# A change to a kernel

A Trainium2 kernel in raw Bass. Each change is traced through the code before it is run; then its result is given, and at the end why.

## The inputs

From the reference program:

~~~python
kernel_name = 'mk_vit_tower_d2_tok_img512_r4_66d335'
~~~

The reference program's inputs, by name, type and shape:

~~~text
x: float32 [8, 32, 32, 29]
L0_tok_W: float32 [29, 128]
L0_attn_Wq: float32 [128, 128]
L0_attn_bq: float32 [128]
L0_attn_Wk: float32 [128, 128]
L0_attn_bk: float32 [128]
L0_attn_Wv: float32 [128, 128]
L0_attn_bv: float32 [128]
L0_attn_Wo: float32 [128, 128]
L0_attn_bo: float32 [128]
L0_attn_gamma: float32 [128]
L0_attn_beta: float32 [128]
L0_ffn_attn_w: float32 [128, 1]
L0_ffn_attn_b: float32 [1]
L0_ffn_gate_w: float32 [128, 8]
L0_ffn_gate_b: float32 [8]
L0_ffn_w1: float32 [8, 128, 512]
L0_ffn_b1: float32 [8, 512]
L0_ffn_w2: float32 [8, 512, 128]
L0_ffn_b2: float32 [8, 128]
L1_attn_W_qkv: float32 [128, 384]
L1_attn_b_qkv: float32 [384]
L1_attn_W_proj: float32 [128, 128]
L1_attn_b_proj: float32 [128]
L1_ffn_Wr: float32 [128, 8]
L1_ffn_W1: float32 [8, 128, 512]
L1_ffn_b1: float32 [8, 512]
L1_ffn_W2: float32 [8, 512, 128]
L1_ffn_b2: float32 [8, 128]
~~~

## The kernel

This version passes the check below. Parts that the changes do not touch are left out, as marked.

~~~python
from contextlib import ExitStack
import concourse.bass as bass
from concourse import mybir
F32 = mybir.dt.float32
F32R = mybir.dt.float32r
BF16 = mybir.dt.bfloat16
I32 = mybir.dt.int32
U32 = mybir.dt.uint32
ALU = mybir.AluOpType
ACT = mybir.ActivationFunctionType
AX = mybir.AxisListType.X
P = 128
EPS = 1e-5
CH = 512
TPC = CH // P
ROW = P + 2
LIMIT = 60.0
class Tally:
    def __init__(self, start, parity=0):
        self.start, self.count, self.parity = start, 0, parity
    def next(self):
        self.count += 1
        return self.start + self.count
    def buffer(self):
        return (self.parity + self.count + 1) % 2
    def ends(self, count):
        assert self.count == count, (self.count, count)
# ... lines 28 to 30 left out
    def sb(self, name, shape, dt=F32):
        return self.ctx.enter_context(self.nc.sbuf_tensor(f"{self.tag}_{name}", shape, dt))
    def ps(self, name, shape):
        return self.ctx.enter_context(self.nc.psum_tensor(f"{self.tag}_{name}", shape, F32))
    def sem(self, name):
        return self.ctx.enter_context(self.nc.semaphore(f"{self.tag}_{name}"))
def split_f32r(nc, eng, hi, lo, src):
    nc.vector.tensor_copy(hi, src)
    eng.drain()
    return nc.vector.tensor_tensor(lo, src, hi.bitcast(F32), ALU.subtract)
def product(nc, out, w_hi, w_lo, x_hi, x_lo, first=True, last=True):
    nc.tensor.matmul(out, w_lo, x_hi, start=first, stop=False)
    nc.tensor.matmul(out, w_hi, x_lo, start=False, stop=False)
    return nc.tensor.matmul(out, w_hi, x_hi, start=False, stop=last)
def normalise(nc, dve, src, dst, stat, mv, veps, rs, var_done, rs_done, n, tiles=TPC):
    for i in range(tiles):
        nc.vector.bn_stats(stat[:, i, :], src(i))
    dve.drain()
    for i in range(tiles):
        nc.vector.bn_aggr(mv[:, i, :], stat[:, i, :])
    dve.drain()
    nc.vector.tensor_scalar(veps[:, :], mv[:, :, 1], EPS, None, ALU.add).then_inc(var_done, 1)
    dve.wait_ge(rs_done, n)
    for i in range(tiles):
        last = nc.vector.tensor_scalar(dst(i), src(i), mv[:, i, 0:1], rs[:, i:i + 1], ALU.subtract, ALU.mult)
    return last
def moments(nc, dve, src, stat, mv, veps, var_done, tiles=TPC):
    for i in range(tiles):
        nc.vector.bn_stats(stat[:, i, :], src(i))
    dve.drain()
    for i in range(tiles):
        nc.vector.bn_aggr(mv[:, i, :], stat[:, i, :])
    dve.drain()
    nc.vector.tensor_scalar(veps[:, :], mv[:, :, 1], EPS, None, ALU.add).then_inc(var_done, 1)
def standardise(nc, src, dst, mv, rs, tiles=TPC):
    for i in range(tiles):
        last = nc.vector.tensor_scalar(dst(i), src(i), mv[:, i, 0:1], rs[:, i:i + 1], ALU.subtract, ALU.mult)
    return last
def embed_and_attend(nc, H, ident, half, mean1, rstd1, score1, ins, B, S, D, NH):
    DH = D // NH
    T = S // P
    KT = NH
    F = ins["xT"].shape[0]
    CPB = S // CH
# ... lines 75 to 99 left out
    with ExitStack() as ctx:
# ... lines 101 to 111 left out
        bcol = c.sb("bcol", [D, 2])
        brow = c.sb("brow", [P, 5, D])
        nT = [c.sb(f"nT{ch}", [D, CH]) for ch in range(CPB)]
        nT_hi, nT_lo = ([c.sb(f"{n}{ch}", [D, CH], F32R) for ch in range(CPB)] for n in ("nT_hi", "nT_lo"))
        qf = [[c.sb(f"{n}f{ch}", [D, CH]) for ch in range(CPB)] for n in "qk"]
        sq = [[c.sb(f"{n}sq{ch}", [D, CH], BF16) for ch in range(CPB)] for n in "qk"]
# ... lines 118 to 134 left out
        dk = [nc.dram_tensor(f"kparts{p}", [D, 2, 2, HALF], F32).ap() for p in range(2)]
        psS = [c.ps(f"psS{p}", [P, 2, CH]) for p in range(NSC)]
        psO, psA = c.ps("psO", [P, CH]), c.ps("psA", [P, CH])
# ... lines 138 to 149 left out
        def rounds(batch):
            for b in range(B):
                batch(b, b % 2, b > 0, b + 1 < B)
# ... lines 153 to 333 left out
            def scores(b, par, u):
                if u >= UNITS:
                    b, par, u = b + 1, 1 - par, u - UNITS
                if u == 0:
                    pe.wait_ge(stack_in, (b + 1) * STACK)
                    pe.wait_ge(guard_in, (b + 1) * GUARD)
                hp, rest = divmod(u, UPP)
                a, kt = divmod(rest, KT)
                for p in range(2):
                    last = nc.tensor.matmul(psS[score_buffer(u)][:, p, :], ks[par][64 * p:64 * p + KG, kt, hp * P:(hp + 1) * P],
                                            queries(par, hp, p, a), start=True, stop=True)
                last.then_inc(qk_done, 1)
# ... lines 346 to 356 left out
            def turn(pair):
                pe.wait_ge(o_evac, pair + 2)
                for i in range(4):
                    last = nc.tensor.transpose(psA[:, i * P:(i + 1) * P], o_sb[:, i * P:(i + 1) * P], ident[:, :])
                last.then_inc(ht_ps, 1)
# ... lines 362 to 366 left out
            def project(pair):
                pe.wait_ge(ctxT_done, pair + 1)
                for p in range(2):
                    last = nc.tensor.matmul(psA[:, p * P:(p + 1) * P], ctxT[:, p, :], w_raw[:, 3, :], start=True, stop=True)
                last.then_inc(op_done, 1)
# ... lines 372 to 612 left out
def rank(nc, dve, out, more, same, p, lower):
    shape = list(more.shape)
    mine, theirs = p.unsqueeze(3).broadcast_to(shape), p.unsqueeze(2).broadcast_to(shape)
    nc.vector.tensor_tensor(more, theirs, mine, ALU.is_gt)
    nc.vector.tensor_tensor(same, theirs, mine, ALU.is_equal)
    dve.drain()
    nc.vector.tensor_tensor(same, same, lower.unsqueeze(1).broadcast_to(shape), ALU.mult)
    dve.drain()
    nc.vector.tensor_tensor(more, more, same, ALU.add)
    dve.drain()
    return nc.vector.tensor_reduce(out, more, AX, ALU.add)
class Items:
    def __init__(self, R, rounds, per_x, per_w):
        self.R, self.rounds, self.per_x, self.per_w = R, rounds, per_x, per_w
# ... lines 627 to 645 left out
def expert_items(nc, c, block, items, ident, rows, raw1, raw2, rawb1, rawb2, out_func, rows_wait, rows_next, weigh,
                 raw1_in, raw2_in, w1_done, w2_done, x_ps, t_ps, NB, D):
    HID = NB * P
    R = items.R
    x_hi, x_lo = ([c.sb(f"{n}{i}", [D, CH], F32R) for i in range(2)] for n in ("x_hi", "x_lo"))
# ... lines 651 to 658 left out
    psX = c.ps("psX", [P, CH])
    psT = c.ps("psT", [P, CH])
    hi_done, x_done, h_ps, g_done, lo_done, y_ps, y_done, t_read = (c.sem(n) for n in "hi_done x_done h_ps g_done lo_done y_ps y_done t_read".split())
# ... lines 662 to 665 left out
        def hidden(it, k, then=None):
# ... lines 667 to 677 left out
        def first_bits(it, k):
            j = items.x_of(it, k)
            act.wait_ge(x_ps, j + 1)
            nc.scalar.activation(x_hi[xb(it, k)][:, :], psX[:, :], ACT.Copy).then_inc(hi_done, 1)
# ... lines 682 to 751 left out
        def split_x(it, k):
            j, b = items.x_of(it, k), xb(it, k)
            dve.wait_ge(hi_done, j + 1)
            nc.vector.tensor_tensor(x_lo[b][:, :], psX[:, :], x_hi[b][:, :].bitcast(F32), ALU.subtract).then_inc(x_done, 1)
# ... lines 756 to 798 left out
    E = ins["w1"].shape[0]
    T = S // P
    NT = B * T
    K = 2
# ... lines 803 to 805 left out
        attn_b, ones = c.sb("attn_b", [P, 1]), c.sb("ones", [P, P])
# ... lines 807 to 813 left out
        lg, pr = c.sb("lg", [B, E]), c.sb("pr", [B, 1, E])
        nmx, sm, rsm = c.sb("nmx", [B, 1]), c.sb("sm", [B, 1]), c.sb("rsm", [B, 1])
        beats, ties, rk = c.sb("beats", [B, 1, E, E]), c.sb("ties", [B, 1, E, E]), c.sb("rk", [B, 1, E])
        lower = c.sb("lower", [P, E, E])
        places = c.sb("places", [P, 2, K, E])
        sel, val = c.sb("sel", [B, K, E]), c.sb("val", [B, K, E])
# ... lines 820 to 822 left out
        psX, psT = c.ps("psX", [P, CH]), c.ps("psT", [P, CH])
        tab_in, mx_done, pool_done, exp_done, gate_out, gate_in, pe_gate, dve_gate = (c.sem(n) for n in (
            "tab_in mx_done pool_done exp_done gate_out gate_in pe_gate dve_gate").split())
# ... lines 826 to 920 left out
def sequence_experts(nc, H, ident, mean1, rstd1, gate, chosen, ins, B, S, D):
    E, _, HID = ins["w1"].shape
    NB = HID // P
    T = S // P
    CPB = S // CH
    K = 2
    assert NB == 4 and CPB == 2
    with ExitStack() as ctx:
# ... lines 929 to 934 left out
        step, f_done, x_ps, t_ps, w1_done, w2_done = (c.sem(n) for n in "step f_done x_ps t_ps w1_done w2_done".split())
# ... lines 936 to 939 left out
        def _(sp):
            def load(b, r, which):
                e = sp.value_load(chosen[0:1, bass.ds(b * K + r, 1)], min_val=0, max_val=E - 1)
                if which == 1:
                    sp.dma_start(raw1[r][:, :], ins["w1"][bass.ds(e, 1), :, :].rearrange("o d h -> d (o h)")).then_inc(raw1_in[r], 16)
                    sp.dma_start(rawb1[r][:, :], ins["b1"][bass.ds(e, 1), :, :].rearrange("o p n -> p (o n)")).then_inc(raw1_in[r], 16)
                else:
                    sp.dma_start(raw2[r][:, :, :], ins["w2"][bass.ds(e, 1), :, :].rearrange("o (n p) d -> p (o n) d", p=P)).then_inc(raw2_in[r], 16)
                    sp.dma_start(rawb2[r][:, :], ins["b2"][bass.ds(e, 1), :].rearrange("o p -> p o")).then_inc(raw2_in[r], 16)
# ... lines 949 to 951 left out
            with sp.Fori(0, B - 1) as b:
                for r in range(K):
                    for which, done in ((1, w1_done), (2, w2_done)):
                        sp.wait_ge(done, b * K + (r + 1))
                        sp.sem_inc(step, 1)
                        load(b + 1, r, which)
        def rows_wait(pe, it, k):
            pe.wait_ge(f_done, items.x_of(it, k) + 1)
        def rows_next(dve, it, k, does):
            if items.new_x((k + 3) % items.R) and does(3):
                b, k = items.at(it, k, 3)
                j, ch = items.x_of(b, k), k // K
                if not (isinstance(j, int) and j == 0):
                    dve.wait_ge(x_ps, j)
# ... lines 966 to 969 left out
                last.then_inc(f_done, 1)
        def weigh(dve, psT, b, k):
            ch, r = divmod(k, K)
            dve.wait_ge(t_ps, b * items.R + (k + 3))
            out = H[:, bass.ds(b * T + ch * TPC, TPC), :]
            return nc.vector.scalar_tensor_tensor(out, psT[:, :].rearrange("p (i d) -> p i d", d=D), gate[:, bass.ds(b, 1), r], out,
                                                  ALU.mult, ALU.add)
        expert_items(nc, c, block, items, ident, lambda it, k: f, raw1, raw2, rawb1, rawb2, ACT.Gelu, rows_wait, rows_next, weigh,
# ... lines 978 to 984 stand in the diff
    T = S // P
    G = SB // SG
    E = ins["Wr"].shape[1]
# ... lines 988 to 993 stand in the diff
        f, xT = [c.sb(f"f{p}", [P, T, D]) for p in range(2)], c.sb("xT", [D, S])
        x_hi, x_lo = c.sb("x_hi", [D, S], F32R), c.sb("x_lo", [D, S], F32R)
        w_qk, w_v, w_proj, w_r = c.sb("w_qk", [D, 2, D]), c.sb("w_v", [D, D]), c.sb("w_proj", [D, D]), c.sb("w_r", [D, E])
# ... lines 997 to 1003 stand in the diff
        qk = [c.sb(n, [D, S]) for n in ("q", "k")]
        v = c.sb("v", [P, G, D])
        mx, sm = c.sb("mx", [P, G]), c.sb("sm", [P, G])
# ... lines 1007 to 1162 stand in the diff
                        last = nc.tensor.matmul(psS[a * SB:(a + 1) * SB, g * SB:(g + 1) * SB], place(qk[0], g * SG + a), place(qk[1], g * SG + a),
                                                start=True, stop=True)
                last.then_inc(s_ps, 1)
            def attend(b):
# ... lines 1167 to 1173 stand in the diff
                    last.then_inc(o_ps, 1)
# ... lines 1175 to 1253 stand in the diff
                nc.vector.reciprocal(sm[:, :], sm[:, :])
# ... lines 1255 to 1340 stand in the diff
    M = B * S // CH
    with ExitStack() as ctx:
        c = Core(nc, ctx, "g1")
        ones = c.sb("ones", [P, P])
        n_f, n_i = c.sb("n_f", [1, 1, E]), c.sb("n_i", [1, E], I32)
        mark, upto = c.sb("mark", [1, E, M]), c.sb("upto", [1, E, E])
        tiles, ends = c.sb("tiles", [1, 1, E]), c.sb("ends", [1, 1, E])
# ... lines 1348 to 1353 left out
        tab_in, ready, n_ps, counted, done, padded = (c.sem(n) for n in "tab_in ready n_ps counted done padded".split())
        with nc.Block() as block:
            @block.sync
            def _(sp):
                for dst, n in ((upto[:, :, :], "upto"), (steps[:, :, :], "steps"), (number[:, :], "number"), (pad_place[:, :, :], "pad_place")):
                    sp.dma_start(dst, ins[n]).then_inc(tab_in, 16)
                sp.wait_ge(done, 1)
                for e in range(E + 1):
                    first = e * STRIDE if e == E else e * STRIDE + sp.value_load(n_i[0:1, e:e + 1], min_val=0, max_val=B * S)
                    sp.dma_start(queue[bass.ds(first, CH), :].rearrange("(p i) c -> p i c", p=P), pad[:, :, :]).then_inc(padded, 16)
                sp.wait_ge(padded, 16 * (E + 1))
# ... lines 1365 to 1372 stand in the diff
                nc.tensor.matmul(ps[:, 0:E], ones[:, :], counts[:, :], start=True, stop=True).then_inc(n_ps, 1)
            @block.vector
            def _(dve):
                nc.vector.memset(ones[:, :], 1.0).then_inc(ready, 1)
                nc.vector.memset(pad[:, :, :], 0.0)
                dve.drain()
                dve.wait_ge(tab_in, 16 * 4)
# ... lines 1380 to 1413 left out
def token_experts(nc, queue, result, tile_e, tile_row, ident, ins, B, S, D):
    E, _, HID = ins["W1"].shape
    NB = HID // P
    N = tile_e.shape[1]
    assert NB == 4 and N % 4 == 0
    with ExitStack() as ctx:
# ... lines 1420 to 1424 left out
        rows = [c.sb(f"rows{i}", [P, TPC, ROW]) for i in range(2)]
        meta = [c.sb(f"meta{i}", [P, TPC, 2]) for i in range(4)]
        idx = [c.sb(f"idx{i}", [P, TPC], U32) for i in range(2)]
        out = [c.sb(f"out{i}", [P, TPC, D]) for i in range(2)]
        step, x_ps, t_ps, w1_done, w2_done, meta_done, out_ready, waited = (c.sem(n) for n in "step x_ps t_ps w1_done w2_done meta_done out_ready waited".split())
        raw1_in, raw2_in, rows_in, sent = ([c.sem(f"{n}{i}") for i in range(2)] for n in ("raw1_in", "raw2_in", "rows_in", "sent"))
# ... lines 1431 to 1479 left out
        def weigh(dve, psT, it, k):
# ... lines 1481 to 1485 left out
            last = nc.vector.tensor_tensor(out[k % 2][:, :, :], psT[:, :].rearrange("p (i d) -> p i d", d=D),
# ... lines 1487 to 1492 left out
def add_results(nc, H, result, out, B, S, D):
    T = S // P
    with ExitStack() as ctx:
# ... lines 1496 to 1498 left out
        both, summed, stored = c.sem("both"), c.sem("summed"), c.sem("stored")
        with nc.Block() as block:
            def load(eng, k):
                for b in range(B):
                    rows = result[k * B * S + b * S:k * B * S + (b + 1) * S, :]
                    eng.dma_start(y[b][k][:, :, :], rows.rearrange("(t p) d -> p t d", p=P)).then_inc(y_in[b], 16)
            @block.sync
            def _(sp):
# ... lines 1507 to 1512 left out
            def _(act):
                load(act, 1)
            @block.gpsimd
            def _(pool):
# ... lines 1517 to 1520 left out
            def _(dve):
                for b in range(B):
                    dve.wait_ge(both, b + 1)
                    h = H[:, b * T:(b + 1) * T, :]
                    nc.vector.tensor_tensor(h, h, y[b][0][:, :, :], ALU.add).then_inc(summed, 1)
def tower(nc, ins, out):
    B, S, D, NH = 8, 1024, 128, 8
    nc.disable_value_cache = True
    with ExitStack() as ctx:
        c = Core(nc, ctx, "all")
        H = c.sb("H", [P, B * S // P, D])
        ident = c.sb("ident", [P, P])
        half = c.sb("half", [P, 8])
        mean1, rstd1, score1 = (c.sb(n, [P, B * S // P]) for n in ("mean1", "rstd1", "score1"))
        ld = c.sem("ld")
        with nc.Block() as block:
            @block.sync
            def _(sp):
                sp.dma_start(ident[:, :], ins["ident"]).then_inc(ld, 16)
                sp.wait_ge(ld, 16)
            @block.vector
            def _(dve):
                nc.vector.memset(half[:, :], -0.5)
        embed_and_attend(nc, H, ident, half, mean1, rstd1, score1, ins, B, S, D, NH)
        gate, chosen = c.sb("gate", [P, B, 2]), c.sb("chosen", [1, B * 2], I32)
        sequence_gates(nc, H, mean1, rstd1, score1, gate, chosen, ins, B, S, D)
        sequence_experts(nc, H, ident, mean1, rstd1, gate, chosen, ins, B, S, D)
        E = ins["Wr"].shape[1]
        K = 2
        counts = c.sb("counts", [P, E])
        tiles = -(-(K * B * S // CH + E - 1) // 4) * 4
# ... lines 1552 to 1560 stand in the diff
        add_results(nc, H, result, out, B, S, D)
def host(inputs):
    import math
    import numpy as np
    g = {k: np.asarray(v) for k, v in inputs.items()}
    b, h, w, f = g["x"].shape
    S, D = h * w, g["L0_tok_W"].shape[1]
    pos = np.arange(2 * S, dtype=np.float32)[:, None]
# ... lines 1569 to 1577 left out
    E, B = 8, b
# ... lines 1579 to 1590 left out
    CH, K = 512, 2
    M, N = b * S // CH, -(-(K * b * S // CH + 7) // 4) * 4
    a["before"] = np.triu(np.ones((128, 128), np.float32), 1)
    a["base"] = np.tile((np.arange(8) * (b * S + CH)).astype(np.float32), (128, 1, 1))
    a["place_of"] = (np.arange(128)[:, None, None] + np.arange(K)[:, None] * b * S + np.arange(b * S // 128) * 128).astype(np.int32)
    a["upto"] = np.tril(np.ones((8, 8), np.float32))[None]
    a["steps"] = (np.arange(M) * CH).astype(np.float32)[None, None]
    a["number"] = np.arange(N).astype(np.float32)[None]
    a["pad_place"] = np.tile((K * b * S + np.arange(128)).astype(np.int32)[:, None, None], (1, 4, 1))
# ... lines 1600 to 1605 stand in the diff
def kernel(**inputs):
    import numpy as np
    import concourse.bacc as bacc
    from concourse.bass_utils import run_bass_kernel_spmd
    arrays = host(inputs)
    shape = inputs["x"].shape
    S, D = shape[1] * shape[2], inputs["L0_tok_W"].shape[1]
    nc = bacc.Bacc("TRN2", target_bir_lowering=False, num_devices=1)
    ins = {n: nc.dram_tensor(n, a.shape, mybir.dt.from_np(a.dtype), kind="ExternalInput").ap() for n, a in arrays.items()}
# ... lines 1615 to 1618 left out
~~~

## The check

Each version is built for the chip and then run in the instruction-level simulator with its race detector on. The run must end, and the outputs must be finite and agree with the reference within bounds. A version can fail by a data race, a semaphore race, a deadlock, NaN or inf, wrong values, a read of memory that it has not written, or a refusal by the build. The simulator fills memory that was never written with NaN and refuses most reads of bytes that still belong to an earlier tile. The race detector takes semaphore waits and drains, with what follows from them, as order. Queue order serves between TensorE's matmuls and transposes, except in the row-tile case below; on another engine it does not order a compute instruction's write after an earlier compute instruction's read, whatever the distance. It also counts as data races, when nothing orders them, two engines on one PSUM bank and 32-partition quadrant, reads included; two matmuls from different row tiles of one tiling mode into one bank and quadrant; and two Pool instructions in which different Q7 cores both read or both write the same 16 partitions, the cores being counted from each operand's start partition. A wait on an engine's compute instruction covers its earlier compute instructions. Most reads of SBUF or PSUM bytes last written under another tensor's name are refused, padding included.

## Change 1, to the kernel above

~~~diff
--- before.py
+++ after.py
@@ -978,7 +978,7 @@
                      raw1_in, raw2_in, w1_done, w2_done, x_ps, t_ps, NB, D)
 def send_rows(pool, queue, rows, idx, k, T, sent):
     for t in range(T):
-        pool.indirect_dma_start(queue, bass.IndirectOffsetOnAxis(ap=idx[:, k, t:t + 1], axis=0), rows[:, t, :], None).then_inc(sent, 16)
+        pool.indirect_dma_start(queue, bass.IndirectOffsetOnAxis(ap=idx[:, k, t:t + 1], axis=0), rows[:, k, t, :], None).then_inc(sent, 16)
 def block_attention(nc, H, queue, counts, row, idx, sent, ident, half, ins, B, S, D):
     SB = 32
     SG = P // SB
@@ -988,6 +988,8 @@
     CPB = S // CH
     K = 2
     SCALE = float(D // 8) ** -0.5
+    NROW = len(row)
+    HIDE = -3.0e38
     assert S == SB * SB and G == T and CPB == 2
     with ExitStack() as ctx:
         c = Core(nc, ctx, "a1")
@@ -997,7 +999,8 @@
         w_hi, w_lo = c.sb("w_hi", [D, 2, D], F32R), c.sb("w_lo", [D, 2, D], F32R)
         bcol = c.sb("bcol", [D, 3])
         brow, ones = c.sb("brow", [1, CH]), c.sb("ones", [1, P])
-        lower = c.sb("lower", [P, E, E])
+        b_hi, b_lo, ones_r = c.sb("b_hi", [1, CH], F32R), c.sb("b_lo", [1, CH], F32R), c.sb("ones_r", [1, P], F32R)
+        rev = c.sb("rev", [P, 1, E])
         before, all_ones = c.sb("before", [P, P]), c.sb("all_ones", [P, P])
         base = c.sb("base", [P, 1, E])
         place_of = c.sb("place_of", [P, K, B * T], I32)
@@ -1007,156 +1010,169 @@
         sc, pr = c.sb("sc", [P, G, SB]), c.sb("pr", [P, G, SB])
         diag = c.sb("diag", [P, G, P])
         oT, zT = c.sb("oT", [D, S]), c.sb("zT", [D, S])
-        both, sel, pos, vals = (c.sb(n, [P, T, E]) for n in ("both", "sel", "pos", "vals"))
-        slot, newc = c.sb("slot", [P, T]), c.sb("newc", [P, E])
-        stat, mv = c.sb("stat", [P, T, 6]), c.sb("mv", [P, T, 2])
-        veps, rs = c.sb("veps", [P, T]), c.sb("rs", [P, T])
-        lg, el = c.sb("lg", [P, T, E]), c.sb("el", [P, T, E])
-        beats, ties = c.sb("beats", [P, T, E, E]), c.sb("ties", [P, T, E, E])
-        rk, gm, gs = c.sb("rk", [P, T, E]), c.sb("gm", [P, T]), c.sb("gs", [P, T])
+        sel, vals = c.sb("sel", [P, K, T, E]), c.sb("vals", [P, K, T, E])
+        same, left, pos, both = (c.sb(n, [P, T, E]) for n in ("same", "left", "pos", "both"))
+        top, first_, gap, ex, den = c.sb("top", [P, K, T]), c.sb("first", [P, K, T]), c.sb("gap", [P, T]), c.sb("ex", [P, T]), c.sb("den", [P, T])
+        slot, newc = c.sb("slot", [P, K, T]), c.sb("newc", [P, E])
+        norm_x, norm_z = ((c.sb(f"stat_{n}", [P, T, 6]), c.sb(f"mv_{n}", [P, T, 2]), c.sb(f"veps_{n}", [P, T]), c.sb(f"rs_{n}", [P, T]))
+                          for n in "xz")
         psX = [c.ps(f"psX{i}", [P, CH]) for i in range(2)]
         psQ = [c.ps(f"psQ{i}", [P, CH]) for i in range(2)]
         psO = [c.ps(f"psO{i}", [P, CH]) for i in range(2)]
         psS, psR = c.ps("psS", [P, CH]), c.ps("psR", [P, CH])
         SC, TE = G * SB, T * E
-        (w_in, ready, var_done, rs_done, f_done, x_ps, hi_done, x_done, qk_ps, qk_done, v_ps, v_done, s_ps, sub_done, exp_done,
-         diag_done, o_ps, o_done, p_ps, h_done, zn_done, z_ps, z_done, l_ps, lsub_done, lexp_done, row_done, sel_done, pos_ps, slot_done, waited) = (c.sem(n) for n in (
-            "w_in ready var_done rs_done f_done x_ps hi_done x_done qk_ps qk_done v_ps v_done s_ps sub_done exp_done "
-            "diag_done o_ps o_done p_ps h_done zn_done z_ps z_done l_ps lsub_done lexp_done row_done sel_done pos_ps slot_done waited").split())
-        def rounds(eng, iteration):
-            iteration(0, 0, False, True, True)
-            iteration(1, 1, True, True, True)
-            with eng.Fori(1, B // 2 - 1) as it:
-                for i in range(2):
-                    iteration(it * 2 + i, i, True, True, True)
-            iteration(B - 2, 0, True, True, False)
-            iteration(B - 1, 1, True, False, False)
-        def roots_before(b):
-            return 2 + b * 2 if not isinstance(b, int) or b < B - 1 else 2 + (B - 2) * 2 + 1
+        (w_in, cleared, ready, var_x, root_x, var_z, root_z, f_done, x_ps, hi_done, x_done, xt_done, qk_ps, qk_done, v_ps, v_done, s_ps,
+         sub_done, exp_done, diag_done, o_ps, o_done, p_ps, h_done, zn_done, z_ps, z_done, l_ps, gap_done, ex_done, row_done, sel_done,
+         pos_ps, slot_done) = (c.sem(n) for n in (
+            "w_in cleared ready var_x root_x var_z root_z f_done x_ps hi_done x_done xt_done qk_ps qk_done v_ps v_done s_ps "
+            "sub_done exp_done diag_done o_ps o_done p_ps h_done zn_done z_ps z_done l_ps gap_done ex_done row_done sel_done "
+            "pos_ps slot_done").split())
+        W_IN = 16 * 10
         block = ctx.enter_context(nc.Block())
         @block.sync
         def _(sp):
             for dst, n in ((w_qk[:, :, :], "Wqk"), (w_v[:, :], "Wv1"), (w_proj[:, :], "Wproj"), (w_r[:, :], "Wr"),
-                           (bcol[:, :], "b_qkv"), (lower[:, :, :], "lower"), (before[:, :], "before"), (base[:, :, :], "base"),
+                           (bcol[:, :], "b_qkv"), (rev[:, :, :], "rev"), (before[:, :], "before"), (base[:, :, :], "base"),
                            (place_of[:, :, :], "place_of")):
                 sp.dma_start(dst, ins[n]).then_inc(w_in, 16)
             sp.dma_start(brow[:, :].rearrange("o (i d) -> o i d", d=D),
                          ins["b_proj"].rearrange("(o i d) -> o i d", o=1, i=1).broadcast_to([1, TPC, D])).then_inc(w_in, 16)
         @block.gpsimd
         def _(pool):
-            def root(n):
-                pool.wait_ge(var_done, n)
-                nc.gpsimd.tensor_tensor(rs[:, :], veps[:, :], half[:, 0:T], ALU.pow).then_inc(rs_done, 1)
-            def send(n, par, k):
+            def root(norm, var, root_, n):
+                pool.wait_ge(var, n + 1)
+                nc.gpsimd.tensor_tensor(norm[3][:, :], norm[2][:, :], half[:, 0:T], ALU.pow).then_inc(root_, 1)
+            def send(n, lo, hi):
                 pool.wait_ge(slot_done, n + 1)
                 pool.wait_ge(row_done, n + 1)
-                pool.sem_inc(waited, 1)
-                send_rows(pool, queue, row[par][k], idx[par], k, T, sent)
-            def iteration(b, par, z, one, two):
-                sends = not isinstance(b, int) or b >= 2
-                n = roots_before(b)
-                for i in range(2 if two else 1):
-                    if sends and two:
-                        send(b - 2, par, i)
-                    elif sends and not two and i == 0:
-                        send(b - 2, par, 0)
-                        send(b - 2, par, 1)
-                    root(n + (i + 1))
-            for i in range(2):
-                root(i + 1)
-            rounds(pool, iteration)
-            for k in range(K):
-                send(B - 2, 0, k)
+                for i in range(lo, hi):
+                    k, t = divmod(i, T)
+                    pool.indirect_dma_start(queue, bass.IndirectOffsetOnAxis(ap=idx[n % NROW][:, k, t:t + 1], axis=0),
+                                            row[n % NROW][:, k, t, :], None).then_inc(sent[n % NROW], 16)
+            nc.gpsimd.memset(diag[:, :, :], 0.0)
+            nc.gpsimd.memset(all_ones[:, :], 1.0)
+            nc.gpsimd.memset(counts[:, :], 0.0)
+            pool.drain()
+            pool.sem_inc(cleared, 1)
+            root(norm_x, var_x, root_x, 0)
+            root(norm_x, var_x, root_x, 1)
+            for b in range(B):
+                if b >= 2:
+                    send(b - 2, 0, 3)
+                if b + 2 < B:
+                    root(norm_x, var_x, root_x, b + 2)
+                if b >= 2:
+                    send(b - 2, 3, 12)
+                root(norm_z, var_z, root_z, b)
+                if b >= 2:
+                    send(b - 2, 12, 2 * T)
+            send(B - 2, 0, 2 * T)
         @block.scalar
         def _(act):
-            def copy_z(n):
-                if not (isinstance(n, int) and n == 0):
+            def first_bits(n, ch):
+                nc.scalar.activation(x_hi[:, ch * CH:(ch + 1) * CH], xT[:, ch * CH:(ch + 1) * CH], ACT.Copy).then_inc(hi_done, 1)
+            def places(n, ch):
+                act.wait_ge(x_ps, n * CPB + (ch + 1))
+                nc.scalar.activation(xT[:, :].rearrange("d (s i) -> d i s", i=SB)[:, ch * SB // 2:(ch + 1) * SB // 2, :],
+                                     psX[ch][:, :].rearrange("d (i s) -> d i s", s=SB), ACT.Copy).then_inc(xt_done, 1)
+            def copy_z(n, ch):
+                if n and ch == 0:
                     act.wait_ge(l_ps, n)
-                for ch in range(CPB):
-                    act.wait_ge(z_ps, n * CPB + (ch + 1))
-                    nc.scalar.activation(zT[:, ch * CH:(ch + 1) * CH], psX[ch][:, :], ACT.Copy).then_inc(z_done, 1)
-            def copy_x(n):
-                if not (isinstance(n, int) and n == 0):
-                    act.wait_ge(v_ps, n * 2)
-                for ch in range(CPB):
-                    act.wait_ge(x_ps, n * CPB + (ch + 1))
-                    nc.scalar.activation(xT[:, :].rearrange("d (s i) -> d i s", i=SB)[:, ch * SB // 2:(ch + 1) * SB // 2, :],
-                                         psX[ch][:, :].rearrange("d (i s) -> d i s", s=SB), ACT.Copy)
-                    nc.scalar.activation(x_hi[:, ch * CH:(ch + 1) * CH], psX[ch][:, :], ACT.Copy).then_inc(hi_done, 1)
-            def project_read(n):
-                if not (isinstance(n, int) and n == 0):
+                act.wait_ge(z_ps, n * CPB + (ch + 1))
+                nc.scalar.activation(zT[:, ch * CH:(ch + 1) * CH], psQ[ch][:, :], ACT.Copy).then_inc(z_done, 1)
+            def copy_rows(n):
+                act.wait_ge(zn_done, n + 1)
+                nc.scalar.activation(row[n % NROW][:, 1, :, 0:D], row[n % NROW][:, 0, :, 0:D], ACT.Copy).then_inc(row_done, 1)
+            def queries_keys(n, ch):
+                if n and ch == 0:
                     act.wait_ge(s_ps, n)
-                for m in range(4):
-                    act.wait_ge(qk_ps, n * 4 + (m + 1))
-                    ch, i = divmod(m, 2)
-                    nc.scalar.activation(qk[i][:, ch * CH:(ch + 1) * CH], psQ[m % 2][:, :], ACT.Identity, bias=bcol[:, i:i + 1]).then_inc(qk_done, 1)
-                act.wait_ge(o_ps, n * 2 + 1)
+                for i in range(2):
+                    act.wait_ge(qk_ps, n * 4 + (2 * ch + i + 1))
+                    nc.scalar.activation(qk[i][:, ch * CH:(ch + 1) * CH], psQ[i][:, :], ACT.Identity, bias=bcol[:, i:i + 1]).then_inc(qk_done, 1)
+            def values(n):
                 for h in range(2):
                     act.wait_ge(v_ps, n * 2 + (h + 1))
                     nc.scalar.activation(v[:, h * TPC:(h + 1) * TPC, :], psX[h][:, :].rearrange("p (i d) -> p i d", d=D), ACT.Copy).then_inc(v_done, 1)
+            def attended(b):
+                tokens = oT[:, :].rearrange("d (i s) -> d s i", s=SB)
+                if b:
+                    act.wait_ge(p_ps, b * 2)
+                for h in range(2):
+                    act.wait_ge(o_ps, b * 2 + (h + 1))
+                    nc.scalar.activation(tokens[:, h * SB // 2:(h + 1) * SB // 2, :], psO[h][:, :].rearrange("d (s i) -> d s i", i=SB),
+                                         ACT.Identity, bias=bcol[:, 2:3]).then_inc(o_done, 1)
             def route_exp(n):
-                act.wait_ge(lsub_done, n + 1)
-                nc.scalar.activation(el[:, :, :], lg[:, :, :], ACT.Exp).then_inc(lexp_done, 1)
-            def iteration(b, par, z, one, two):
+                act.wait_ge(gap_done, n + 1)
+                nc.scalar.activation(ex[:, :], gap[:, :], ACT.Exp).then_inc(ex_done, 1)
+            act.wait_ge(w_in, W_IN)
+            for ch in range(CPB):
+                places(0, ch)
+            act.drain()
+            for ch in range(CPB):
+                first_bits(0, ch)
+            for ch in range(CPB):
+                queries_keys(0, ch)
+            values(0)
+            for b in range(B):
+                if b + 1 < B:
+                    places(b + 1, 0)
                 act.wait_ge(sub_done, b + 1)
                 nc.scalar.activation(pr[:, :, :], sc[:, :, :], ACT.Exp, scale=SCALE).then_inc(exp_done, 1)
-                if z:
-                    copy_z(b - 1)
-                tokens = oT[:, :].rearrange("d (i s) -> d s i", s=SB)
-                act.wait_ge(p_ps, b * 2 + 1)
-                for h in range(2):
-                    act.wait_ge(o_ps, b * 2 + (h + 2))
-                    nc.scalar.activation(tokens[:, h * SB // 2:(h + 1) * SB // 2, :], psO[h][:, :].rearrange("d (s i) -> d s i", i=SB), ACT.Identity, bias=bcol[:, 2:3]).then_inc(o_done, 1)
-                if one:
-                    copy_x(b + 1)
-                    project_read(b + 1)
-                if z:
+                if b + 1 < B:
+                    places(b + 1, 1)
+                    act.drain()
+                    for ch in range(CPB):
+                        first_bits(b + 1, ch)
+                if b:
+                    for ch in range(CPB):
+                        copy_z(b - 1, ch)
+                if b:
+                    copy_rows(b - 1)
+                attended(b)
+                if b:
                     route_exp(b - 1)
-                copy_rows(b, par)
-            def copy_rows(n, par):
-                act.wait_ge(zn_done, n + 1)
-                nc.scalar.activation(row[par][1][:, :, 0:D], row[par][0][:, :, 0:D], ACT.Copy).then_inc(row_done, 1)
-            act.wait_ge(w_in, 16 * 10)
-            copy_x(0)
-            project_read(0)
-            rounds(act, iteration)
-            copy_z(B - 1)
+                if b + 1 < B:
+                    for ch in range(CPB):
+                        queries_keys(b + 1, ch)
+                    values(b + 1)
+            for ch in range(CPB):
+                copy_z(B - 1, ch)
+            copy_rows(B - 1)
             route_exp(B - 1)
         @block.tensor
         def _(pe):
-            def turn(n, par, free):
+            def turn(n):
                 pe.wait_ge(f_done, n + 1)
                 for ch in range(CPB):
-                    if free is not None:
-                        pe.wait_ge(free[0], free[1] + ch)
+                    if n:
+                        pe.wait_ge(v_done, (n - 1) * 2 + (ch + 1))
                     for i in range(TPC):
-                        last = nc.tensor.transpose(psX[ch][:, i * P:(i + 1) * P], f[par][:, ch * TPC + i, :], ident[:, :])
+                        last = nc.tensor.transpose(psX[ch][:, i * P:(i + 1) * P], f[n % 2][:, ch * TPC + i, :], ident[:, :])
                     last.then_inc(x_ps, 1)
-            def turn_z(n, par):
+            def turn_z(n):
                 pe.wait_ge(zn_done, n + 1)
                 for ch in range(CPB):
                     for i in range(TPC):
-                        last = nc.tensor.transpose(psX[ch][:, i * P:(i + 1) * P], row[par][0][:, ch * TPC + i, 0:D], ident[:, :])
+                        last = nc.tensor.transpose(psQ[ch][:, i * P:(i + 1) * P], row[n % NROW][:, 0, ch * TPC + i, 0:D], ident[:, :])
                     last.then_inc(z_ps, 1)
-            def project(n):
-                first = isinstance(n, int) and n == 0
-                for m in range(4):
-                    ch, i = divmod(m, 2)
-                    pe.wait_ge(x_done, n * CPB + (ch + 1))
-                    if not first or m >= 2:
-                        pe.wait_ge(qk_done, n * 4 + (m - 1))
-                    cols = slice(ch * CH, (ch + 1) * CH)
-                    product(nc, psQ[m % 2][:, :], w_hi[:, i, :], w_lo[:, i, :], x_hi[:, cols], x_lo[:, cols]).then_inc(qk_ps, 1)
+            def project(n, ch):
+                pe.wait_ge(x_done, n * CPB + (ch + 1))
+                cols = slice(ch * CH, (ch + 1) * CH)
+                for i in range(2):
+                    if ch:
+                        pe.wait_ge(qk_done, n * 4 + (i + 1))
+                    product(nc, psQ[i][:, :], w_hi[:, i, :], w_lo[:, i, :], x_hi[:, cols], x_lo[:, cols]).then_inc(qk_ps, 1)
             def place(src, s):
-                return src[:, :].rearrange("d (i s) -> d s i", s=SB)[:, s, :]
+                return src[:, s * SB:(s + 1) * SB]
             def values(n):
+                pe.wait_ge(xt_done, n * CPB + CPB)
                 for g in range(G):
                     last = nc.tensor.matmul(psX[g // TPC][:, g % TPC * D:(g % TPC + 1) * D], xT[:, g * P:(g + 1) * P], w_v[:, :], start=True, stop=True)
                     if g % TPC == TPC - 1:
                         last.then_inc(v_ps, 1)
             def scores(n):
                 pe.wait_ge(qk_done, n * 4 + 4)
-                if not (isinstance(n, int) and n == 0):
+                if n:
                     pe.wait_ge(sub_done, n)
                 for g in range(G):
                     for a in range(SG):
@@ -1167,7 +1183,8 @@
                 pe.wait_ge(diag_done, b + 1)
                 pe.wait_ge(v_done, b * 2 + 2)
                 for h in range(2):
-                    pe.wait_ge(h_done, b * 2 + (h + 1))
+                    if b:
+                        pe.wait_ge(h_done, (b - 1) * 2 + (h + 1))
                     for i in range(TPC):
                         g = h * TPC + i
                         last = nc.tensor.matmul(psO[h][:, i * P:(i + 1) * P], v[:, g, :], diag[:, g, :], start=True, stop=True)
@@ -1175,79 +1192,81 @@
             def output(b):
                 pe.wait_ge(o_done, b * 2 + 2)
                 for h in range(2):
-                    nc.tensor.matmul(psO[h][:, :], ones[:, :], brow[:, :], start=True, stop=False)
+                    nc.tensor.matmul(psO[h][:, :], ones_r[:, :], b_lo[:, :], start=True, stop=False)
+                    nc.tensor.matmul(psO[h][:, :], ones_r[:, :], b_hi[:, :], start=False, stop=False)
                     for i in range(TPC):
                         t = h * TPC + i
                         last = nc.tensor.matmul(psO[h][:, i * P:(i + 1) * P], oT[:, t * P:(t + 1) * P], w_proj[:, :], start=False, stop=(i == TPC - 1))
                     last.then_inc(p_ps, 1)
             def logits(n):
                 pe.wait_ge(z_done, (n + 1) * CPB)
-                if not (isinstance(n, int) and n == 0):
-                    pe.wait_ge(slot_done, n)
+                if n:
+                    pe.wait_ge(sel_done, n)
                 for t in range(T):
                     last = nc.tensor.matmul(psR[:, t * E:(t + 1) * E], zT[:, t * P:(t + 1) * P], w_r[:, :], start=True, stop=True)
                 last.then_inc(l_ps, 1)
             def positions(n):
                 pe.wait_ge(sel_done, n + 1)
+                if n:
+                    pe.wait_ge(slot_done, n)
                 nc.tensor.matmul(psR[:, TE:2 * TE], before[:, :], both[:, :, :], start=True, stop=False)
                 nc.tensor.matmul(psR[:, TE:2 * TE], all_ones[:, :], counts[:, :].unsqueeze(1).broadcast_to([P, T, E]), start=False, stop=False)
                 for d in range(1, T):
                     last = nc.tensor.matmul(psR[:, TE + d * E:2 * TE], all_ones[:, :], both[:, 0:T - d, :], start=False, stop=(d == T - 1))
                 last.then_inc(pos_ps, 1)
-            def iteration(b, par, z, one, two):
-                if z:
-                    pe.wait_ge(v_done, b * 2 + 2)
-                    turn_z(b - 1, 1 - par)
+            pe.wait_ge(ready, 1)
+            pe.wait_ge(cleared, 1)
+            turn(0)
+            for ch in range(CPB):
+                project(0, ch)
+            values(0)
+            scores(0)
+            for b in range(B):
+                if b + 1 < B:
+                    turn(b + 1)
+                if b:
+                    turn_z(b - 1)
+                    logits(b - 1)
                 attend(b)
-                if z:
-                    logits(b - 1)
-                if one:
-                    turn(b + 1, 1 - par, (z_done, b * CPB - (CPB - 1)) if z else (v_done, 1))
+                if b + 1 < B:
+                    project(b + 1, 0)
                 output(b)
-                if one:
-                    project(b + 1)
-                if z:
+                if b:
                     positions(b - 1)
-                if one:
+                if b + 1 < B:
+                    project(b + 1, 1)
                     values(b + 1)
                     scores(b + 1)
-            pe.sem_inc(o_ps, 1)
-            pe.sem_inc(p_ps, 1)
-            pe.wait_ge(ready, 1)
-            turn(0, 0, None)
-            project(0)
-            values(0)
-            scores(0)
-            rounds(pe, iteration)
-            pe.wait_ge(z_done, (B - 1) * CPB)
-            turn_z(B - 1, 1)
+            turn_z(B - 1)
             logits(B - 1)
             positions(B - 1)
         @block.vector
         def _(dve):
-            norms = Tally(0)
-            def normal(n, dst, done, turns):
-                normalise(nc, dve, lambda i: H[:, bass.ds(n * T + i, 1), :], dst, stat, mv, veps, rs, var_done, rs_done,
-                          turns.next(), T).then_inc(done, 1)
-            def normal_x(n, par, turns):
-                normal(n, lambda i: f[par][:, i:i + 1, :], f_done, turns)
-            def normal_z(n, par, turns):
-                if not isinstance(n, int) or n >= 2:
-                    dve.wait_ge(sent, (n - 1) * (16 * K * T))
-                normal(n, lambda i: row[par][0][:, i:i + 1, 0:D], zn_done, turns)
+            def tile(n, i):
+                return H[:, bass.ds(n * T + i, 1), :]
+            def moments_of(n, norm, var):
+                stat, mv, veps, _ = norm
+                moments(nc, dve, lambda i: tile(n, i), stat, mv, veps, var, T)
+            def apply_x(n):
+                dve.wait_ge(root_x, n + 1)
+                standardise(nc, lambda i: tile(n, i), lambda i: f[n % 2][:, i:i + 1, :], norm_x[1], norm_x[3], T).then_inc(f_done, 1)
+            def apply_z(n):
+                dve.wait_ge(root_z, n + 1)
+                if n >= NROW:
+                    dve.wait_ge(sent[n % NROW], n // NROW * (16 * K * T))
+                standardise(nc, lambda i: tile(n, i), lambda i: row[n % NROW][:, 0, i:i + 1, 0:D], norm_z[1], norm_z[3], T).then_inc(zn_done, 1)
             def split_x(n):
-                if not (isinstance(n, int) and n == 0):
-                    dve.wait_ge(v_ps, n * 2)
                 for ch in range(CPB):
                     cols = slice(ch * CH, (ch + 1) * CH)
                     dve.wait_ge(hi_done, n * CPB + (ch + 1))
-                    nc.vector.tensor_tensor(x_lo[:, cols], psX[ch][:, :], x_hi[:, cols].bitcast(F32), ALU.subtract).then_inc(x_done, 1)
-            def attention(b):
+                    nc.vector.tensor_tensor(x_lo[:, cols], xT[:, cols], x_hi[:, cols].bitcast(F32), ALU.subtract).then_inc(x_done, 1)
+            def shift(b):
                 s = psS[:, 0:SC].rearrange("p (g j) -> p g j", j=SB)
                 dve.wait_ge(s_ps, b + 1)
                 nc.vector.tensor_reduce(mx[:, :], s, AX, ALU.max)
                 dve.drain()
                 nc.vector.tensor_tensor(sc[:, :, :], s, mx[:, :].unsqueeze(2).broadcast_to([P, G, SB]), ALU.subtract).then_inc(sub_done, 1)
+            def weights(b):
                 dve.wait_ge(exp_done, b + 1)
                 nc.vector.tensor_reduce(sm[:, :], pr[:, :, :], AX, ALU.add)
                 dve.drain()
@@ -1255,86 +1274,91 @@
                 dve.drain()
                 nc.vector.tensor_tensor(pr[:, :, :], pr[:, :, :], sm[:, :].unsqueeze(2).broadcast_to([P, G, SB]), ALU.mult)
                 dve.drain()
-                dve.wait_ge(o_ps, b * 2 + 1)
+                if b:
+                    dve.wait_ge(o_ps, b * 2)
                 for a in range(SG):
                     rows = slice(a * SB, (a + 1) * SB)
                     last = nc.vector.transpose(diag[rows, :, rows], pr[rows, :, :])
                 last.then_inc(diag_done, 1)
             def add(b):
                 for h in range(2):
-                    dve.wait_ge(p_ps, b * 2 + (h + 2))
+                    dve.wait_ge(p_ps, b * 2 + (h + 1))
                     out = H[:, bass.ds(b * T + h * TPC, TPC), :]
                     nc.vector.tensor_tensor(out, out, psO[h][:, :].rearrange("p (i d) -> p i d", d=D), ALU.add).then_inc(h_done, 1)
+                dve.drain()
             def choose(n):
+                whole = [P, T, E]
+                order = rev[:, :, :].broadcast_to(whole)
+                lg = psR[:, 0:TE].rearrange("p (t e) -> p t e", e=E)
                 dve.wait_ge(l_ps, n + 1)
-                whole = [P, T, E]
-                nc.vector.tensor_copy(lg[:, :, :], psR[:, 0:TE].rearrange("p (t e) -> p t e", e=E))
-                dve.drain()
-                rank(nc, dve, rk[:, :, :], beats[:, :, :, :], ties[:, :, :, :], lg[:, :, :], lower[:, :, :])
-                nc.vector.tensor_reduce(gm[:, :], lg[:, :, :], AX, ALU.max)
-                dve.drain()
-                nc.vector.tensor_tensor(lg[:, :, :], lg[:, :, :], gm[:, :].unsqueeze(2).broadcast_to(whole), ALU.subtract).then_inc(lsub_done, 1)
-                nc.vector.tensor_scalar(both[:, :, :], rk[:, :, :], 2.0, None, ALU.is_lt).then_inc(sel_done, 1)
+                for k, src in ((0, lg), (1, left[:, :, :])):
+                    nc.vector.tensor_reduce(top[:, k, :], src, AX, ALU.max)
+                    dve.drain()
+                    nc.vector.tensor_tensor(same[:, :, :], src, top[:, k, :].unsqueeze(2).broadcast_to(whole), ALU.is_equal)
+                    dve.drain()
+                    nc.vector.tensor_tensor(same[:, :, :], same[:, :, :], order, ALU.mult)
+                    dve.drain()
+                    nc.vector.tensor_reduce(first_[:, k, :], same[:, :, :], AX, ALU.max)
+                    dve.drain()
+                    nc.vector.tensor_tensor(sel[:, k, :, :], order, first_[:, k, :].unsqueeze(2).broadcast_to(whole), ALU.is_equal)
+                    dve.drain()
+                    if k == 0:
+                        nc.vector.scalar_tensor_tensor(left[:, :, :], sel[:, 0, :, :], HIDE, lg, ALU.mult, ALU.add)
+                        dve.drain()
+                nc.vector.tensor_tensor(both[:, :, :], sel[:, 0, :, :], sel[:, 1, :, :], ALU.add).then_inc(sel_done, 1)
+                nc.vector.tensor_tensor(gap[:, :], top[:, 1, :], top[:, 0, :], ALU.subtract).then_inc(gap_done, 1)
                 dve.drain()
                 nc.vector.tensor_reduce(newc[:, :], both[:, :, :].rearrange("p t e -> p e t"), AX, ALU.add)
-            def route(n, par):
-                whole = [P, T, E]
-                dve.wait_ge(lexp_done, n + 1)
-                nc.vector.tensor_tensor(el[:, :, :], el[:, :, :], both[:, :, :], ALU.mult)
-                dve.drain()
-                nc.vector.tensor_reduce(gs[:, :], el[:, :, :], AX, ALU.add)
-                dve.drain()
-                nc.vector.reciprocal(gs[:, :], gs[:, :])
-                dve.drain()
-                nc.vector.tensor_tensor(el[:, :, :], el[:, :, :], gs[:, :].unsqueeze(2).broadcast_to(whole), ALU.mult)
+            def route(n):
+                r = row[n % NROW]
+                dve.wait_ge(ex_done, n + 1)
+                nc.vector.tensor_scalar(den[:, :], ex[:, :], 1.0, None, ALU.add)
                 dve.wait_ge(pos_ps, n + 1)
                 nc.vector.tensor_tensor(pos[:, :, :], psR[:, TE:2 * TE].rearrange("p (t e) -> p t e", e=E),
-                                        base[:, :, :].broadcast_to(whole), ALU.add)
+                                        base[:, :, :].broadcast_to([P, T, E]), ALU.add)
+                dve.drain()
+                nc.vector.reciprocal(r[:, 0, :, D + 1:D + 2], den[:, :].unsqueeze(2))
+                nc.vector.tensor_tensor(vals[:, :, :, :], sel[:, :, :, :], pos[:, :, :].unsqueeze(1).broadcast_to([P, K, T, E]), ALU.mult)
+                dve.drain()
+                nc.vector.tensor_tensor(r[:, 1, :, D + 1:D + 2], ex[:, :].unsqueeze(2), r[:, 0, :, D + 1:D + 2], ALU.mult)
+                nc.vector.tensor_reduce(slot[:, :, :], vals[:, :, :, :], AX, ALU.add)
+                nc.vector.tensor_copy(r[:, :, :, D:D + 1].bitcast(I32), place_of[:, :, n * T:(n + 1) * T].unsqueeze(3))
                 nc.vector.tensor_tensor(counts[:, :], counts[:, :], newc[:, :], ALU.add)
-                for k in range(K):
-                    dve.drain()
-                    nc.vector.tensor_scalar(sel[:, :, :], rk[:, :, :], float(k), None, ALU.is_equal)
-                    dve.drain()
-                    nc.vector.tensor_tensor(vals[:, :, :], sel[:, :, :], pos[:, :, :], ALU.mult)
-                    dve.drain()
-                    nc.vector.tensor_reduce(slot[:, :], vals[:, :, :], AX, ALU.add)
-                    dve.drain()
-                    nc.vector.tensor_copy(idx[par][:, k, :], slot[:, :])
-                    nc.vector.tensor_tensor(vals[:, :, :], sel[:, :, :], el[:, :, :], ALU.mult)
-                    dve.drain()
-                    nc.vector.tensor_reduce(row[par][k][:, :, D + 1:D + 2], vals[:, :, :], AX, ALU.add)
-                    nc.vector.tensor_copy(row[par][k][:, :, D:D + 1].bitcast(I32), place_of[:, k, bass.ds(n * T, T)].unsqueeze(2))
+                dve.drain()
+                nc.vector.tensor_copy(idx[n % NROW][:, :, :], slot[:, :, :])
                 dve.drain()
                 dve.sem_inc(slot_done, 1)
-            def iteration(b, par, z, one, two):
-                turns = Tally(roots_before(b))
-                attention(b)
-                if two:
-                    normal_x(b + 2, par, turns)
-                if one:
+            moments_of(0, norm_x, var_x)
+            nc.vector.memset(ones[:, :], 1.0)
+            dve.drain()
+            nc.vector.tensor_copy(ones_r[:, :], ones[:, :])
+            dve.wait_ge(w_in, W_IN)
+            split_f32r(nc, dve, b_hi[:, :], b_lo[:, :], brow[:, :])
+            split_f32r(nc, dve, w_hi[:, :, :], w_lo[:, :, :], w_qk[:, :, :]).then_inc(ready, 1)
+            apply_x(0)
+            dve.drain()
+            moments_of(1, norm_x, var_x)
+            split_x(0)
+            apply_x(1)
+            dve.wait_ge(cleared, 1)
+            for b in range(B):
+                shift(b)
+                if b + 2 < B:
+                    moments_of(b + 2, norm_x, var_x)
+                weights(b)
+                if b + 1 < B:
                     split_x(b + 1)
-                if z:
+                if b:
                     choose(b - 1)
+                if b + 2 < B:
+                    apply_x(b + 2)
                 add(b)
-                dve.drain()
-                normal_z(b, par, turns)
-                if z:
-                    route(b - 1, 1 - par)
-                turns.ends(2 if two else 1)
-            dve.sem_inc(h_done, 2)
-            nc.vector.memset(diag[:, :, :], 0.0)
-            nc.vector.memset(ones[:, :], 1.0)
-            nc.vector.memset(all_ones[:, :], 1.0)
-            nc.vector.memset(counts[:, :], 0.0)
-            dve.wait_ge(w_in, 16 * 10)
-            split_f32r(nc, dve, w_hi[:, :, :], w_lo[:, :, :], w_qk[:, :, :]).then_inc(ready, 1)
-            turns = Tally(0)
-            normal_x(0, 0, turns)
-            split_x(0)
-            normal_x(1, 1, turns)
-            rounds(dve, iteration)
+                moments_of(b, norm_z, var_z)
+                if b:
+                    route(b - 1)
+                apply_z(b)
             choose(B - 1)
-            route(B - 1, 1)
+            route(B - 1)
 def plan_tiles(nc, queue, counts, row, idx, sent, tile_e, tile_row, ins, E, B, S, D):
     STRIDE = B * S + CH
     N = tile_e.shape[1]
@@ -1365,8 +1389,9 @@
             @block.gpsimd
             def _(pool):
                 for k in range(2):
-                    send_rows(pool, queue, row[1][k], idx[1], k, S // P, sent)
-                pool.wait_ge(sent, B * 16 * 2 * (S // P))
+                    send_rows(pool, queue, row[(B - 1) % len(row)], idx[(B - 1) % len(row)], k, S // P, sent[(B - 1) % len(row)])
+                for p in range(len(row)):
+                    pool.wait_ge(sent[p], len(range(p, B, len(row))) * 16 * 2 * (S // P))
             @block.tensor
             def _(pe):
                 pe.wait_ge(ready, 1)
@@ -1552,9 +1577,9 @@
         tile_e, tile_row = c.sb("tile_e", [1, tiles], I32), c.sb("tile_row", [1, tiles], I32)
         queue = nc.dram_tensor("queue", [E * (B * S + CH) + CH, ROW], F32).ap()
         result = nc.dram_tensor("result", [K * B * S, D], F32).ap()
-        row = [[c.sb(f"row{p}{k}", [P, S // P, ROW]) for k in range(K)] for p in range(2)]
-        idx = [c.sb(f"idx{p}", [P, K, S // P], U32) for p in range(2)]
-        sent = c.sem("sent")
+        row = [c.sb(f"row{p}", [P, K, S // P, ROW]) for p in range(3)]
+        idx = [c.sb(f"idx{p}", [P, K, S // P], U32) for p in range(3)]
+        sent = [c.sem(f"sent{p}") for p in range(3)]
         block_attention(nc, H, queue, counts, row, idx, sent, ident, half, ins, B, S, D)
         plan_tiles(nc, queue, counts, row, idx, sent, tile_e, tile_row, ins, E, B, S, D)
         token_experts(nc, queue, result, tile_e, tile_row, ident, ins, B, S, D)
@@ -1600,6 +1625,7 @@
     T = S // 128
     a["own"] = np.tile((np.arange(B * T)[:, None] // T == np.arange(B)).astype(np.float32), (128, 1, 1))
     a["lower"] = np.tile(np.tril(np.ones((E, E), np.float32), -1), (128, 1, 1))
+    a["rev"] = np.tile((E - np.arange(E)).astype(np.float32), (128, 1, 1))
     r, e = np.meshgrid(np.arange(2), np.arange(E), indexing="ij")
     a["places"] = np.tile(np.stack([r, e]).astype(np.float32), (128, 1, 1, 1))
     return {k: np.ascontiguousarray(v) for k, v in a.items()}
~~~

### Trace

1. Hunks in order.
- `send_rows`: source becomes `rows[:, k, t, :]`.
- Constants `NROW` = 3, `HIDE`.
- New `b_hi`, `b_lo`, `ones_r` (F32R) and `rev`; `lower` goes.
- Large hunk: new tiles `same`, `left`, `top`, `first_`, `gap`, `ex`, `den`, larger `sel` and `vals`, separate `norm_x`/`norm_z`; new semaphores `cleared`, `var_x`, `root_x`, `var_z`, `root_z`, `xt_done`, `gap_done`, `ex_done`; `Fori` loops unrolled; the memsets of `diag`, `all_ones` and `counts` move to Pool; `first_bits` reads `xT`; `turn_z` and `copy_z` move to `psQ`; `place` becomes contiguous.
- `attend`, `output`, `logits`, `positions`: new wait counts, two-part bias, new TensorE order.
- VectorE: `choose`, `route` rewritten, new order.
- `plan_tiles`, `tower`, `host`: three `row`/`idx`/`sent` buffers, `rev` input.

2. Layout. `places` writes column i·32+s of `psX` to column s·32+i of `xT`. `x_hi` and `x_lo` now derive from `xT`, so `qk` is permuted likewise, and the contiguous `place` yields the same 32 columns as the old strided view. `W_IN` = 160 matches nine DMAs plus `brow`.

3. Can anything deadlock? Trip b=0: `turn(1)` needs `f_done` 2 (`apply_x(1)`, prologue) and `v_done` 1, 2 (ScalarE `values(0)`, prologue). `apply_x(1)` needs `root_x` 2, from Pool's second prologue `root`, fed by `moments_of(1, ...)`. `attend(0)` needs `diag_done` 1, from `weights(0)` after the exp after `shift(0)`. Trip b=1: `turn_z(0)` needs `apply_z(0)`, last in VectorE trip 0, which needs `root_z` 1 from Pool trip 0. `logits(0)` needs `z_done` 2; ScalarE reaches `copy_z(0)` after the exp, which needs `shift(1)`, which needs `scores(1)` from TensorE trip 0. Trip b=3: `send(1, 0, 3)` needs `slot_done` 2 (`route(1)`, VectorE trip 2) and `row_done` 2 (ScalarE trip 2), both earlier; `apply_z(3)` waits `sent[0]` ≥ 256, whose 16 DMAs Pool issues in trip 2. Every wait points backward.

4. `psX`. `turn(n)` overwrites after `v_done` (n−1)·2+ch+1, the ScalarE read of the previous values. TensorE `values(n)` waits `xt_done` n·2+2, both `places` reads. VectorE no longer touches `psX`.

5. `psQ`, now shared with z. Does `turn_z(b-1)` overwrite before `queries_keys(b)` has read? `scores(b)`, earlier on TensorE, waits `qk_done` b·4+4; in the epilogue `scores(7)` in trip 6 does the same for `turn_z(7)`, and `logits(6)` waited `z_done` 14. Does `project(b+1, 0)` overwrite before `copy_z(b-1)` reads? `logits(b-1)` waits `z_done` b·2 before it. `project(n, 1)` waits `qk_done` n·4+i+1. All three close.

6. `xT`, `x_hi`, `x_lo` overwrites. `places(b+1, 0)` waits `x_ps` 2b+3, from `turn(b+1)`, which follows `values(b)` and `project(b, ·)` on TensorE; a wait on an engine's compute instruction covers its earlier compute instructions. VectorE's `split_x(b)` read is covered too: `project(b, 1)` waited `x_done` 2b+2. `first_bits` follows `act.drain()`. `split_x(b+1)` rewrites `x_lo` after `hi_done`, downstream of the same chain.

7. `psR` holds logits in columns 0–63 and positions in 64–127 of one bank. `choose(n)` now reads it four times, last in the `scalar_tensor_tensor`, before `sel_done`. `positions(n)` waits `sel_done` n+1. Does `logits(n)` write the bank while `route(n-1)` reads positions? The wait changed from `slot_done` n to `sel_done` n. Take `logits(1)`, TensorE trip 2: it waits `z_done` 4, after `turn_z(1)`, which waited `zn_done` 2 from `apply_z(1)`; in VectorE trip 1 `route(0)` precedes `apply_z(1)`, so that increment covers it. Does `choose(n)` overlap `positions(n-1)`? `l_ps` n+1 comes later on TensorE. The `start=True` of `positions` clears the bank's written-bits only; the Trainium skill, "PSUM — Partial Sum Buffer", says data stay, and the logits are already consumed.

8. `psO` and `output`. `attend(b)` waits `h_done` (b−1)·2+h+1 for `add(b-1)`; `output(b)` waits `o_done` 2b+2. One `start=True` per bank, then accumulation of `b_hi` and slices. `b_lo` and `ones_r` are written before the instruction carrying `ready`. The pre-increments of `o_ps`, `p_ps`, `h_done` are gone and each count dropped accordingly: `attended(1)` waits `p_ps` 2 and `o_ps` 3, 4.

9. `norm_x`. `moments_of(b+2)` rewrites `mv_x` after `apply_x(b+1)` read it in trip b−1; the `dve.drain()` in `add` lies between, and for b=0 the drain in `shift(0)`. `root(norm_x, n)` rewrites `rs_x` after `var_x` n+1, later on VectorE than `apply_x(n-1)`. `veps_x` is rewritten after `apply_x` waited the previous root. `norm_z`: `moments_of(b)` follows `apply_z(b-1)` with drains between, and `apply_z(b-1)` itself began with the `root_z` b wait. `apply_x(b+2)` rewrites `f[b%2]` after `shift(b)` waited `s_ps` b+1, later than `turn(b)`.

10. `counts`, `both`, `diag`. Pool's memsets precede `pool.drain()` and `cleared`; TensorE and VectorE both wait `cleared`. `route(n)` adds to `counts` after `pos_ps` n+1; `positions(n)` reads after `slot_done` n. `choose(n)` rewrites `both` after `l_ps` n+1, later than `positions(n-1)`. `newc` is reduced after a drain and read in `route` after further drains. `gap` is rewritten after `route(n-1)` waited `ex_done` n; `route_exp(n)` rewrites `ex` after `gap_done` n+1.

11. `row` and `idx`, three deep. `apply_z(3)` waits 256, `apply_z(6)` waits 512 on `sent[0]`; sends of batch 3 cannot start before `slot_done` 4, which follows `apply_z(3)`, so only one set can meet each wait. `copy_rows(n)` inherits the wait through `zn_done`; `route(n)` follows `apply_z(n)`. Do `route(n)` and `copy_rows(n)` overlap? They write columns 128–129 and 0–127, disjoint bytes. `turn_z(n-3)` reads are covered by `l_ps`. Final counts: 3·256, 3·256, 2·256 for batches {0,3,6}, {1,4,7}, {2,5}; Pool sends 0–6 here and batch 7 in `plan_tiles`.

12. Routing values. `same`·`rev` maximised picks the lowest tied index; `rev` ≥ 1, so exactly one `sel`. `left` = −3e38 + logit stays finite. Weights 1/(1+e^gap) and e^gap/(1+e^gap) equal the old renormalised pair. The reciprocal into `r[:, 0, :, D+1]` is drained before the multiply reads it. Each new VectorE op has at most one PSUM tensor input; free dims stay at three.

13. Space. A third `row` set adds 8320 B, `b_hi`/`b_lo` 4096 B, while `beats`, `ties` free 4096 B; this phase is far below 208 KiB by its printed tiles, and the totals of later phases are left out. Same-engine neighbours: the exp rewrites `pr` after `sub_done` b+1, later than `weights(b-1)`; `weights(b)` follows `moments_of`, on other tiles.

14. Weighing. No unordered access, unmet wait or wrong value was found. The riskiest new access is `logits(n)` writing `psR` without its former `slot_done` wait; `pe.wait_ge(zn_done, n + 1)` in `turn_z` closes it. Residual risk lies in the F32R single-row matmul and SBUF space in later phases. A pass is forecast.

Verdict before the run: it passes the check (chance of passing: 72 in 100).

### Result

The version passed the check. It also gave the right result on a Trainium2 chip.

## Why change 1 passed

A near version failed with a data race:

~~~text
PsumBankConflict: PSUM bank conflict (core 0): DVE READ(a1_psX0) and the earlier Activation READ(a1_psX0) both use PSUM bank 0, partitions 0-31, and nothing orders them: the earlier instruction is Activation instruction #835 and engine DVE is only synchronized with Activation instructions through #833.
Prior Instruction I-13964 : ACT Activation out=[dt.float32@a1_xT_set:[[1024, 128], [1, 16], [32, 32]]] in=[dt.float32@a1_psX0_set:[[512, 128], [1, 512]], 0, 1, 0] func=ActivationFunctionType.Copy  update:S[a1_xt_done]++1
[cut]
~~~

From that version to this one (the hunks that bear on the fault; 4 others are left out):

~~~diff
--- before.py
+++ after.py
@@ -1071,7 +1071,7 @@
         def _(act):
             def first_bits(n, ch):
+                nc.scalar.activation(x_hi[:, ch * CH:(ch + 1) * CH], xT[:, ch * CH:(ch + 1) * CH], ACT.Copy).then_inc(hi_done, 1)
+            def places(n, ch):
                 act.wait_ge(x_ps, n * CPB + (ch + 1))
-                nc.scalar.activation(x_hi[:, ch * CH:(ch + 1) * CH], psX[ch][:, :], ACT.Copy).then_inc(hi_done, 1)
-            def places(n, ch):
                 nc.scalar.activation(xT[:, :].rearrange("d (s i) -> d i s", i=SB)[:, ch * SB // 2:(ch + 1) * SB // 2, :],
                                      psX[ch][:, :].rearrange("d (i s) -> d i s", s=SB), ACT.Copy).then_inc(xt_done, 1)
@@ -1107,7 +1107,8 @@
             act.wait_ge(w_in, W_IN)
             for ch in range(CPB):
+                places(0, ch)
+            act.drain()
+            for ch in range(CPB):
                 first_bits(0, ch)
-            for ch in range(CPB):
-                places(0, ch)
             for ch in range(CPB):
                 queries_keys(0, ch)
@@ -1115,15 +1116,15 @@
             for b in range(B):
                 if b + 1 < B:
-                    first_bits(b + 1, 0)
+                    places(b + 1, 0)
                 act.wait_ge(sub_done, b + 1)
                 nc.scalar.activation(pr[:, :, :], sc[:, :, :], ACT.Exp, scale=SCALE).then_inc(exp_done, 1)
                 if b + 1 < B:
-                    first_bits(b + 1, 1)
+                    places(b + 1, 1)
+                    act.drain()
+                    for ch in range(CPB):
+                        first_bits(b + 1, ch)
                 if b:
                     for ch in range(CPB):
                         copy_z(b - 1, ch)
-                if b + 1 < B:
-                    for ch in range(CPB):
-                        places(b + 1, ch)
                 if b:
                     copy_rows(b - 1)
@@ -1163,5 +1164,5 @@
                     product(nc, psQ[i][:, :], w_hi[:, i, :], w_lo[:, i, :], x_hi[:, cols], x_lo[:, cols]).then_inc(qk_ps, 1)
             def place(src, s):
-                return src[:, :].rearrange("d (i s) -> d s i", s=SB)[:, s, :]
+                return src[:, s * SB:(s + 1) * SB]
             def values(n):
                 pe.wait_ge(xt_done, n * CPB + CPB)
@@ -1259,5 +1260,5 @@
                     cols = slice(ch * CH, (ch + 1) * CH)
                     dve.wait_ge(hi_done, n * CPB + (ch + 1))
-                    nc.vector.tensor_tensor(x_lo[:, cols], psX[ch][:, :], x_hi[:, cols].bitcast(F32), ALU.subtract).then_inc(x_done, 1)
+                    nc.vector.tensor_tensor(x_lo[:, cols], xT[:, cols], x_hi[:, cols].bitcast(F32), ALU.subtract).then_inc(x_done, 1)
             def shift(b):
                 s = psS[:, 0:SC].rearrange("p (g j) -> p g j", j=SB)
~~~

The weakest place is `psX`. The rule comes from the message and from the Trainium skill, "PSUM — Partial Sum Buffer": two engines on one bank and quadrant collide, reads against reads included.

In the near version `split_x` read `psX[ch][:, :]` on VectorE after waiting only on `hi_done`, which `first_bits` incremented. ScalarE issued `places`, its other read of `psX`, after `first_bits`, so that wait did not cover it. The message names this read: I-13964 copies `a1_psX0` into `a1_xT` and updates `xt_done`. It is Activation #835, while VectorE is synchronized only through #833, likely the `first_bits` copy. The kernel before the change also read `psX` from both engines, but `copy_x` issued the `xT` copy before the copy carrying `hi_done`, so the wait covered both.

This version removes VectorE from the bank: `tensor_tensor(x_lo[:, cols], xT[:, cols], ...)`. `first_bits` now reads `xT`, behind `places` and `act.drain()`, and `hi_done` passes that order on to `split_x`. ScalarE is the only reader of `psX`; TensorE overwrites it after `xt_done` and `v_done`. Since `x_hi` and `x_lo` take the permuted order of `xT`, `place` becomes `src[:, s * SB:(s + 1) * SB]`. The near version on a chip: not run.

The trace in hindsight. Step 4 decided it ("VectorE no longer touches `psX`"), with step 6 on the `act.drain()` before `first_bits` and step 2 on `place`. Step 14 ranked `logits(n)` as riskiest; the near version failed on `psX` instead.

Step 7 is false in "reads it four times": `choose` reads `lg` three times, in the max `tensor_reduce`, the `is_equal` and the `scalar_tensor_tensor`; the k=1 pass reads `left`. Its conclusion stands.

Step 13 formed no total for "far below 208 KiB" and rested on left-out lines for later phases. The result settles that doubt and the one on the single-row F32R matmul: the build accepted both, and the chip result was right.

To carry over. When a reorder moves one engine's reads of a PSUM tile that a second engine also reads, check that the semaphore the second engine waits on is incremented by the first engine's last read of that bank or a later compute instruction of that engine, or behind an explicit drain of it or a wait that covers that read, since two reads of one bank and quadrant also conflict.
